# A change to a kernel

A Trainium2 kernel in Tile for eight cores. Each change is traced through the code before it is run; then its result is given, and at the end why.

## The inputs

From the reference program:

~~~python
kernel_name = 'mk_seq_preln_d1_jaxref_r2_58f5d5'
~~~

The reference program's inputs, by name, type and shape, before any split over the cores:

~~~text
L0_attn_hidden_states: bfloat16 [4, 1024, 1024]
L0_attn_Wq: bfloat16 [1024, 1024]
L0_attn_bq: bfloat16 [1024]
L0_attn_Wk: bfloat16 [1024, 1024]
L0_attn_bk: bfloat16 [1024]
L0_attn_Wv: bfloat16 [1024, 1024]
L0_attn_bv: bfloat16 [1024]
L0_ffn_weight: bfloat16 [1024, 1024]
L0_ffn_scale_weight: bfloat16 [1024]
L0_ffn_bias: bfloat16 [1024]
~~~

## The kernel

This version passes the check below.

~~~python
import concourse.bass as bass
from concourse import mybir
from concourse.masks import make_identity
from concourse.kernels.custom_comms.mesh import (
    tile_mesh_allgather_device,
    tile_mesh_alltoall_device,
)
F32 = mybir.dt.float32
BF = mybir.dt.bfloat16
ALU = mybir.AluOpType
ACT = mybir.ActivationFunctionType
AX = mybir.AxisListType
GROUP = [list(range(8))]
HEADS = ("core_b", "hbm")
def input_shard_spec():
    return {
        "L0_attn_hidden_states": ("core_a", None, None),
        "L0_attn_Wq": (None, HEADS),
        "L0_attn_Wk": (None, HEADS),
        "L0_attn_Wv": (None, HEADS),
        "L0_attn_bq": (HEADS,),
        "L0_attn_bk": (HEADS,),
        "L0_attn_bv": (HEADS,),
    }
def kernel(tc, ins, outs):
    nc = tc.nc
    x = ins["L0_attn_hidden_states"]
    out = outs[0]
    P = 128
    with (
        tc.sbuf_pool(name="const", bufs=1) as cp,
        tc.sbuf_pool(name="work", bufs=1) as wp,
        tc.sbuf_pool(name="stream", bufs=3) as sp,
        tc.psum_pool(name="psum", bufs=2) as pp,
    ):
        def ps(tag, shape, dt, bufs):
            return pp.tile(shape, dt, name=tag, tag=tag, bufs=bufs)
        ident = cp.tile([P, P], BF, name="ident")
        make_identity(nc, ident[:])
        blk1 = cp.tile([P, 2, 2, 8], BF, name="blk1")
        nc.vector.memset(blk1[:], 0.0)
        for p in range(2):
            for m in range(2):
                for s in range(2):
                    c = 4 * p + 2 * m + s
                    nc.vector.memset(blk1[64 * s : 64 * s + 64, p, m, c : c + 1], 1.0)
        iota1 = cp.tile([P, 64], BF, name="iota1")
        nc.gpsimd.iota(iota1[:], pattern=[[1, 64]], base=1, channel_multiplier=0,
                       allow_small_or_imprecise_dtypes=True)
        mhalf = cp.tile([P, 8], F32, name="mhalf")
        nc.vector.memset(mhalf[:], -0.5)
        W = {}
        for k in "qkv":
            W[k] = cp.tile([P, 8, 256], BF, name="w" + k)
        def load_w(k):
            nc.scalar.dma_start(out=W[k][:], in_=ins["L0_attn_W" + k].rearrange("(a p) c -> p a c", p=P))
        def load_x(p, t):
            xx = sp.tile([P, 1024], BF, name="xt", tag="xt", bufs=4)
            nc.sync.dma_start(out=xx[:], in_=x[p, t * P : (t + 1) * P, :])
            return xx
        xt0 = [load_x(0, t) for t in range(4)]
        load_w("q")
        brow = cp.tile([P, 2, 2], BF, name="brow")
        with nc.allow_non_contiguous_dma(reason="small bias columns"):
            nc.scalar.dma_start(out=brow[:, 0, :], in_=ins["L0_attn_bq"].rearrange("(m p) -> p m", p=P))
            nc.scalar.dma_start(out=brow[:, 1, :], in_=ins["L0_attn_bk"].rearrange("(m p) -> p m", p=P))
        bcol = cp.tile([P, 2, 2], F32, name="bcol")
        nc.vector.tensor_copy(bcol[:], brow[:])
        load_w("k")
        load_w("v")
        pid = nc.sync.partition_id()
        col0 = (pid % 4) * 256
        bvb = cp.tile([P, 256], BF, name="bvb")
        fbb = cp.tile([P, 1024], BF, name="fbb")
        scl_b = cp.tile([P, 8], BF, name="scl_b")
        scl = cp.tile([P, 8], F32, name="scl")
        def layer_norm(src, dst):
            st = sp.tile([P, 2, 6], F32, name="st")
            for c in range(2):
                nc.vector.bn_stats(st[:, c, :], src[:, c * 512 : (c + 1) * 512])
            mv = sp.tile([P, 2], F32, name="mv")
            nc.vector.bn_aggr(mv[:], st[:])
            rs2 = sp.tile([P, 1], F32, name="rs2")
            nc.vector.tensor_scalar(mv[:, 1:2], mv[:, 1:2], 1e-5, None, op0=ALU.add)
            nc.gpsimd.tensor_tensor(rs2[:], mv[:, 1:2], mhalf[:, 0:1], op=ALU.pow)
            nc.vector.tensor_scalar(dst, src, mv[:, 0:1], rs2[:, 0:1], op0=ALU.subtract, op1=ALU.mult)
        def transpose8(src, dst3, eng):
            tp = ps("tp", [P, 8, P], BF, 2)
            for a in range(8):
                nc.tensor.transpose(tp[:, a, :], src[:, a * P : (a + 1) * P], ident[:])
            if eng == 0:
                nc.vector.tensor_copy(dst3, tp[:])
            else:
                nc.scalar.copy(dst3, tp[:])
        pts = [cp.tile([P, 8, 256], BF, name=f"pt{i}") for i in range(2)]
        for t in pts:
            nc.gpsimd.memset(t[64:128, 0, 0:128], 0.0)
            nc.gpsimd.memset(t[0:64, 0, 128:256], 0.0)
        QA = cp.tile([65, 4, 1024], BF, name="QA")
        KA = cp.tile([65, 4, 1024], BF, name="KA")
        nc.gpsimd.memset(KA[64:65, :, :], 1.0)
        VAs = [cp.tile([P, 8, 4, 65], BF, name=f"VA{i}") for i in range(2)]
        for t in VAs:
            nc.gpsimd.memset(t[:, :, :, 64:65], 1.0)
        gblk = [cp.tile([P, P], BF, name=f"gblk{i}") for i in range(2)]
        for t in gblk:
            nc.gpsimd.memset(t[:], 0.0)
        def vkeys(j):
            return slice(j * P - 64, j * P + 64)
        def big(name):
            return sp.tile([P, 8, 1024], BF, name=name, tag="big", bufs=2)
        xnT = [None, None]
        QT = [wp.tile([P, 2, 1024], BF, name=f"QT{i}") for i in range(2)]
        KT = [wp.tile([P, 2, 1024], BF, name=f"KT{i}") for i in range(2)]
        ul = [wp.tile([P, 8, 256], BF, name=f"ul{i}") for i in range(2)]
        q2s = [None, None]
        nmx = [wp.tile([P, 4, 8], BF, name=f"nmx{i}") for i in range(2)]
        def ln_x(p):
            xnT[p] = big(f"xnT{p}")
            for t in range(8):
                xx = xt0[t] if p == 0 and t < 4 else load_x(p, t)
                xn = sp.tile([P, 1024], BF, name="xn", tag="xn", bufs=2)
                layer_norm(xx[:], xn[:])
                transpose8(xn[:], xnT[p][:, :, t * P : (t + 1) * P], 1)
        def proj(p, k, bi, dst):
            for n in range(2):
                for m in range(2):
                    acc = ps("mm", [P, 512], F32, 2)
                    for a in range(8):
                        nc.tensor.matmul(acc[:], W[k][:, a, m * P : (m + 1) * P],
                                         xnT[p][:, a, n * 512 : (n + 1) * 512], start=a == 0, stop=a == 7)
                    d = slice(n * 512, (n + 1) * 512)
                    nc.scalar.activation(dst[:, m, d], acc[:], ACT.Identity, bias=bcol[:, bi, m : m + 1])
                    if k == "q":
                        nc.scalar.activation(q2s[p][:, m, d], acc[:], ACT.Square, bias=bcol[:, bi, m : m + 1])
        def do_q(p):
            q2s[p] = sp.tile([P, 2, 1024], BF, name="q2", tag="t4", bufs=3)
            proj(p, "q", 0, QT[p])
        def qa(p):
            for s in range(2):
                nc.sync.dma_start(out=QA[0:64, s::2, :], in_=QT[p][64 * s : 64 * s + 64, :, :])
        def do_k(p):
            proj(p, "k", 1, KT[p])
        def ka(p):
            for s in range(2):
                nc.sync.dma_start(out=KA[0:64, s::2, :], in_=KT[p][64 * s : 64 * s + 64, :, :])
        def do_v(p):
            for j in range(8):
                acc = ps("mm", [P, 512], F32, 2)
                for a in range(8):
                    if j == 0:
                        for s in range(2):
                            nc.tensor.matmul(acc[64 * s : 64 * s + 64, 0:256], xnT[p][:, a, 960 * s : 960 * s + 64],
                                             W["v"][:, a, :], start=a == 0, stop=a == 7)
                    else:
                        nc.tensor.matmul(acc[:, 0:256], xnT[p][:, a, vkeys(j)], W["v"][:, a, :],
                                         start=a == 0, stop=a == 7)
                nc.scalar.copy(VAs[p][:, j, :, 0:64], acc[:, 0:256].rearrange("p (h d) -> p h d", d=64))
        def pass1(p):
            for m in range(2):
                for i in range(4):
                    accs = [ps("sc", [P, 512], F32, 3) for _ in range(2)]
                    for bb in range(2):
                        b = 2 * i + bb
                        for s in range(2):
                            q = QT[p][64 * s : 64 * s + 64, m, b * P : (b + 1) * P]
                            o = accs[s][:, bb * 256 : (bb + 1) * 256]
                            kk = KT[p][64 * s : 64 * s + 64, m, :]
                            if b == 0:
                                nc.tensor.matmul(o[:, 64:256], q, kk[:, 0:192], start=True, stop=True)
                                nc.tensor.matmul(o[:, 0:64], q, kk[:, 0:64], start=True, stop=True)
                            elif b == 7:
                                nc.tensor.matmul(o[:, 0:192], q, kk[:, 832:1024], start=True, stop=True)
                                nc.tensor.matmul(o[:, 192:256], q, kk[:, 960:1024], start=True, stop=True)
                            else:
                                nc.tensor.matmul(o, q, kk[:, b * P - 64 : b * P + 192], start=True, stop=True)
                    for s in range(2):
                        nc.vector.tensor_reduce(nmx[p][:, 2 * m + s, 2 * i : 2 * i + 2],
                                                accs[s][:].rearrange("p (b k) -> p b k", k=256),
                                                axis=AX.X, op=ALU.max, negate=True)
        def maxrow(p):
            for m in range(2):
                tpm = ps("tp", [P, 8, P], BF, 2)
                nc.tensor.transpose(tpm[0:16, 0, :], nmx[p][:, 2 * m : 2 * m + 2, :].rearrange("p h b -> p (h b)"),
                                    ident[:])
                nmT = sp.tile([16, P], BF, name="nmT", bufs=2)
                nc.vector.tensor_copy(nmT[:], tpm[0:16, 0, :])
                nc.sync.dma_start(out=QA[64:65, 2 * m : 2 * m + 2, :].rearrange("o h (b q) -> o (h b) q", q=P),
                                  in_=nmT[:])
        def pass2(p):
            VA = VAs[p]
            for h in range(4):
                pt = pts[h % 2]
                for i in range(4):
                    acc = ps("sc", [P, 512], F32, 3)
                    for jj in range(2):
                        j = 2 * i + jj
                        o = acc[:, jj * 256 : (jj + 1) * 256]
                        if j == 0:
                            for s in range(2):
                                nc.tensor.matmul(o[64 * s : 64 * s + 64, s * P : (s + 1) * P],
                                                 KA[:, h, 960 * s : 960 * s + 64], QA[:, h, 896 * s : 896 * s + P],
                                                 start=True, stop=True)
                        else:
                            nc.tensor.matmul(o, KA[:, h, vkeys(j)], QA[:, h, (j - 1) * P : (j + 1) * P],
                                             start=True, stop=True)
                    if i == 0:
                        nc.scalar.activation(pt[0:64, 0, 0:128], acc[0:64, 0:128], ACT.Exp, scale=0.125)
                        nc.scalar.activation(pt[64:128, 0, 128:256], acc[64:128, 128:256], ACT.Exp, scale=0.125)
                        nc.scalar.activation(pt[:, 1, :], acc[:, 256:512], ACT.Exp, scale=0.125)
                    else:
                        nc.scalar.activation(pt[:, 2 * i : 2 * i + 2, :].rearrange("p a k -> p (a k)"), acc[:],
                                             ACT.Exp, scale=0.125)
                for i in range(2):
                    pv = ps("pv", [P, 4, 65], F32, 1)
                    for bb in range(4):
                        b = 4 * i + bb
                        nc.tensor.matmul(pv[:, bb, :], pt[:, b, (0 if b == 0 else 128) : (128 if b == 0 else 256)],
                                         VA[:, b, h, :], start=True, stop=False)
                        j = (b + 1) % 8
                        hs = 128 if b == 7 else 0
                        nc.tensor.matmul(pv[:, bb, :], pt[:, j, hs : hs + 128], VA[:, j, h, :], start=False, stop=True)
                    rv = sp.tile([P, 4, 1], F32, name="rv")
                    nc.vector.reciprocal(rv[:], pv[:, :, 64:65])
                    nc.vector.tensor_tensor(ul[p][:, 4 * i : 4 * i + 4, h * 64 : h * 64 + 64], pv[:, :, 0:64],
                                            rv[:].to_broadcast([P, 4, 64]), op=ALU.mult)
        def norms():
            n2 = wp.tile([8, 1024], F32, name="n2")
            for n in range(2):
                acc = ps("mm", [P, 512], F32, 2)
                for p in range(2):
                    for m in range(2):
                        nc.tensor.matmul(acc[0:8, :], blk1[:, p, m, :], q2s[p][:, m, n * 512 : (n + 1) * 512],
                                         start=p == 0 and m == 0, stop=p == 1 and m == 1)
                nc.scalar.copy(n2[:, n * 512 : (n + 1) * 512], acc[0:8, :])
            return n2
        def topk(n2):
            m8 = wp.tile([8, 64], F32, name="m8")
            nw = [sp.tile([8, 1024], F32, name="nw", tag="t4", bufs=3) for i in range(2)]
            src = n2
            for r in range(8):
                nc.vector.max(m8[:, r * 8 : r * 8 + 8], src[:])
                if r < 7:
                    nc.vector.match_replace(nw[r % 2][:], m8[:, r * 8 : r * 8 + 8], src[:], -1.0)
                    src = nw[r % 2]
            mask = nw[0]
            nc.vector.tensor_scalar(mask[:], n2[:], m8[:, 61:62], None, op0=ALU.is_ge)
            nc.vector.memset(mask[:, 0:1], 1.0)
            nc.vector.memset(mask[:, 1023:1024], 1.0)
            rank = nw[1]
            nc.vector.tensor_tensor_scan(rank[:], mask[:], mask[:], 0.0, op0=ALU.add, op1=ALU.max)
            nc.vector.scalar_tensor_tensor(mask[:], rank[:], 64.0, mask[:], op0=ALU.is_le, op1=ALU.mult)
            rk = wp.tile([8, 1024], BF, name="rk")
            nc.vector.tensor_tensor(rk[:], rank[:], mask[:], op=ALU.mult)
            tpr = ps("tp", [P, 8, P], BF, 2)
            for b in range(8):
                nc.tensor.transpose(tpr[:, b, 0:8], rk[:, b * P : (b + 1) * P], ident[0:8, 0:8])
            rkT = wp.tile([P, 2, 8, 4, 1], BF, name="rkT")
            nc.vector.tensor_copy(rkT[:, :, :, :, 0], tpr[:, :, 0:8].rearrange("p b (u h) -> p u b h", h=4))
            nmk = wp.tile([P, 2, 8, 4, 1], BF, name="nmk")
            nc.vector.tensor_scalar(nmk[:], rkT[:], 0.0, None, op0=ALU.is_equal)
            return rkT, nmk
        def onehot(p):
            S = wp.tile([P, 8, 4, 64], BF, name=f"S{p}")
            for b in range(8):
                nc.vector.tensor_tensor(S[:, b], rkT[:, p, b].to_broadcast([P, 4, 64]),
                                        iota1[:].unsqueeze(1).to_broadcast([P, 4, 64]), op=ALU.is_equal)
            return S
        def global_a(p, S):
            gout = []
            for m in range(2):
                tpq = ps("tp", [P, 8, P], BF, 2)
                for b in range(8):
                    nc.tensor.transpose(tpq[:, b, :], QT[p][:, m, b * P : (b + 1) * P], ident[:])
                Qk = sp.tile([P, 8, P], BF, name="Qk", bufs=1)
                nc.scalar.copy(Qk[:], tpq[:])
                tps = ps("tp", [P, 8, P], BF, 2)
                for b in range(8):
                    nc.tensor.transpose(tps[:, b, :], S[:, b, 2 * m : 2 * m + 2, :].rearrange("p h g -> p (h g)"),
                                        ident[:])
                ST = sp.tile([P, 8, P], BF, name="ST", bufs=4)
                nc.scalar.copy(ST[:], tps[:])
                qg = ps("mm", [P, 512], F32, 2)
                for b in range(8):
                    nc.tensor.matmul(qg[:, 0:128], Qk[:, b, :],
                                     S[:, b, 2 * m : 2 * m + 2, :].rearrange("p h g -> p (h g)"),
                                     start=b == 0, stop=b == 7)
                QgT = sp.tile([P, 64], BF, name="QgT", bufs=2)
                for s in range(2):
                    nc.scalar.copy(QgT[64 * s : 64 * s + 64, :], qg[64 * s : 64 * s + 64, 64 * s : 64 * s + 64])
                gm = sp.tile([P, 2], F32, name="gm", bufs=2)
                accs = []
                for n in range(2):
                    acc = ps("sc", [P, 512], F32, 3)
                    accs.append(acc)
                    for s in range(2):
                        hp = slice(64 * s, 64 * s + 64)
                        nc.tensor.matmul(acc[hp, :], QgT[hp, :], KT[p][hp, m, n * 512 : (n + 1) * 512],
                                         start=True, stop=True)
                    nc.vector.tensor_reduce(gm[:, n : n + 1], acc[:], axis=AX.X, op=ALU.max)
                gb = sp.tile([P, 1], F32, name="gb", bufs=2)
                nc.vector.tensor_tensor(gb[:], gm[:, 0:1], gm[:, 1:2], op=ALU.max)
                gn = sp.tile([P, 1], F32, name="gn", bufs=2)
                nc.vector.tensor_scalar(gn[:], gb[:], -0.125, None, op0=ALU.mult)
                Pg = sp.tile([P, 1024], BF, name="Pg", bufs=2)
                gs = sp.tile([P, 2], F32, name="gs", bufs=2)
                for n in range(2):
                    nc.scalar.activation(Pg[:, n * 512 : (n + 1) * 512], accs[n][:], ACT.Exp, bias=gn[:, 0:1],
                                         scale=0.125, accum_out=gs[:, n : n + 1])
                gt = sp.tile([P, 1], F32, name="gt", bufs=2)
                nc.vector.tensor_tensor(gt[:], gs[:, 0:1], gs[:, 1:2], op=ALU.add)
                gr = sp.tile([P, 1], F32, name="gr", bufs=2)
                nc.vector.reciprocal(gr[:], gt[:])
                tpg = ps("tp", [P, 8, P], BF, 2)
                for j in range(8):
                    if j == 0:
                        for s in range(2):
                            nc.tensor.transpose(tpg[64 * s : 64 * s + 64, 0, :], Pg[:, 960 * s : 960 * s + 64], ident[:])
                    else:
                        nc.tensor.transpose(tpg[:, j, :], Pg[:, vkeys(j)], ident[:])
                PgT = sp.tile([P, 8, P], BF, name="PgT", bufs=1)
                nc.vector.tensor_copy(PgT[:], tpg[:])
                gc = ps("mm", [P, 512], F32, 2)
                for j in range(8):
                    nc.tensor.matmul(gc[:, 0:128].rearrange("p (h d) -> p h d", d=64), PgT[:, j, :],
                                     VAs[p][:, j, 2 * m : 2 * m + 2, 0:64], start=j == 0, stop=j == 7)
                gb2 = gblk2[p][m]
                for s in range(2):
                    hp = slice(64 * s, 64 * s + 64)
                    nc.vector.tensor_scalar(gb2[hp, hp], gc[hp, hp], gr[hp, :], None, op0=ALU.mult)
                gout.append((ST, gb2))
            return gout
        gblk2 = [gblk, [cp.tile([P, P], BF, name=f"gblkb{i}") for i in range(2)]]
        for t in gblk2[1]:
            nc.gpsimd.memset(t[:], 0.0)
        def load_xs(p):
            xs = wp.tile([P, 8, 256], BF, name=f"xs{p}")
            nc.sync.dma_start(out=xs[:], in_=x[p].rearrange("(b t) c -> t b c", t=P)[:, :, bass.ds(col0, 256)])
            return xs
        def addb(xs):
            nc.gpsimd.tensor_tensor(xs[:], xs[:], bvb[:].unsqueeze(1).to_broadcast([P, 8, 256]), op=ALU.add)
        def combine(p, xsb, gout):
            ux = ul[p][:].rearrange("p b (h d) -> p b h d", d=64)
            snd = sp.tile([P, 8, 256], BF, name="snd", tag="snd", bufs=1)
            for i in range(2):
                for b in range(4 * i, 4 * i + 4):
                    nc.gpsimd.tensor_tensor(ux[:, b], ux[:, b], nmk[:, p, b].to_broadcast([P, 4, 64]), op=ALU.mult)
                bs = slice(4 * i, 4 * i + 4)
                nc.gpsimd.tensor_tensor(ul[p][:, bs, :], ul[p][:, bs, :], xsb[:, bs, :], op=ALU.add)
                for m in range(2):
                    ST, gb2 = gout[m]
                    sc = ps("mm", [P, 512], F32, 2)
                    for bb in range(4):
                        nc.tensor.matmul(sc[:, bb * P : (bb + 1) * P], ST[:, 4 * i + bb, :], gb2[:],
                                         start=True, stop=True)
                    nc.vector.tensor_tensor(snd[:, bs, m * P : (m + 1) * P],
                                            sc[:].rearrange("p (b f) -> p b f", f=P),
                                            ul[p][:, bs, m * P : (m + 1) * P], op=ALU.add)
            rcv = sp.tile([P, 8, 256], BF, name="rcv", tag="rcv", bufs=1)
            tile_mesh_alltoall_device(tc, rcv[:], snd[:], replica_groups=GROUP)
            return rcv
        def prep_w():
            wT = big("wT")
            for o in range(8):
                wn = sp.tile([P, 1024], BF, name="wn", tag="wn", bufs=2)
                nc.scalar.dma_start(out=wn[:], in_=ins["L0_ffn_weight"][o * P : (o + 1) * P, :])
                nc.gpsimd.tensor_scalar(wn[:], wn[:], scl[:, o : o + 1], 0.0, op0=ALU.mult, op1=ALU.add)
                transpose8(wn[:], wT[:, :, o * P : (o + 1) * P], 1)
            return wT
        def ffn(p, rcv):
            for j in range(2):
                x1 = rcv[:, 4 * j : 4 * j + 4, :].rearrange("p r f -> p (r f)")
                xn2 = sp.tile([P, 1024], BF, name="xn2", bufs=1)
                layer_norm(x1, xn2[:])
                x2T = sp.tile([P, 8, P], BF, name="x2T", bufs=2)
                transpose8(xn2[:], x2T[:], 1)
                x1b = sp.tile([P, 1024], F32, name="x1b", tag="t4", bufs=3)
                nc.gpsimd.tensor_tensor(x1b[:], x1, fbb[:], op=ALU.add)
                ob = sp.tile([P, 1024], BF, name="ob", bufs=2)
                for hf in range(2):
                    acc = ps("mm", [P, 512], F32, 2)
                    hs = slice(hf * 512, (hf + 1) * 512)
                    for a in range(8):
                        nc.tensor.matmul(acc[:], x2T[:, a, :], wT[:, a, hs], start=a == 0, stop=a == 7)
                    nc.vector.tensor_tensor(ob[:, hs], acc[:], x1b[:, hs], op=ALU.add)
                every = big("every")
                tile_mesh_allgather_device(tc, every[:], ob[:], "R P F -> S P R F", replica_groups=GROUP)
                nc.sync.dma_start(out=out[2 * j + p].rearrange("(r t) c -> t r c", t=P), in_=every[:])
        with tc.manual_schedule(engines={mybir.EngineType.Pool, mybir.EngineType.SP}):
            ln_x(0)
            do_q(0)
            qa(0)
            do_k(0)
            ka(0)
            do_v(0)
            with nc.allow_non_contiguous_dma(reason="scale columns"):
                nc.scalar.dma_start(out=scl_b[:], in_=ins["L0_ffn_scale_weight"].rearrange("(a p) -> p a", p=P))
            nc.scalar.dma_start(out=bvb[:], in_=ins["L0_attn_bv"][:].partition_broadcast(P))
            nc.scalar.dma_start(out=fbb[:], in_=ins["L0_ffn_bias"][:].partition_broadcast(P))
            ln_x(1)
            do_q(1)
            n2 = norms()
            pass1(0)
            maxrow(0)
            rkT, nmk = topk(n2)
            do_k(1)
            do_v(1)
            nc.vector.tensor_copy(scl[:], scl_b[:])
            xs = [load_xs(p) for p in range(2)]
            for p in range(2):
                addb(xs[p])
            pass2(0)
            wT = prep_w()
            qa(1)
            ka(1)
            S0 = onehot(0)
            g0 = global_a(0, S0)
            rcv0 = combine(0, xs[0], g0)
            pass1(1)
            maxrow(1)
            S1 = onehot(1)
            g1 = global_a(1, S1)
            ffn(0, rcv0)
            pass2(1)
            rcv1 = combine(1, xs[1], g1)
            ffn(1, rcv1)
~~~

## The check

Each version is built for the chip and then run in the instruction-level simulator with its race detector on. The run must end, and the outputs must be finite and agree with the reference within bounds. A version can fail by a data race, a semaphore race, a deadlock, NaN or inf, wrong values, a read of memory that it has not written, or a refusal by the build. The simulator fills memory that was never written with NaN and refuses most reads of bytes that still belong to an earlier tile. Tile gives a tile its slot at its first write; tiles of one tag take their slots in the order in which the code first writes them, while other ready work may be reordered; a deadlock over slots is found when the kernel is built. The race detector takes semaphore waits and drains, with what follows from them, as order. Queue order serves between TensorE's matmuls and transposes, except in the row-tile case below; on another engine it does not order a compute instruction's write after an earlier compute instruction's read, whatever the distance. It also counts as data races, when nothing orders them, two engines on one PSUM bank and 32-partition quadrant, reads included; two matmuls from different row tiles of one tiling mode into one bank and quadrant; and two Pool instructions in which different Q7 cores both read or both write the same 16 partitions, the cores being counted from each operand's start partition. A wait on an engine's compute instruction covers its earlier compute instructions. Most reads of SBUF or PSUM bytes last written under another tensor's name are refused, padding included.

## Change 1, to the kernel above

~~~diff
--- before.py
+++ after.py
@@ -32,18 +32,25 @@
         tc.sbuf_pool(name="work", bufs=1) as wp,
         tc.sbuf_pool(name="stream", bufs=3) as sp,
         tc.psum_pool(name="psum", bufs=2) as pp,
+        tc.tile_pool(name="dram", bufs=1, space=bass.MemoryType.DRAM) as dp,
     ):
         def ps(tag, shape, dt, bufs):
             return pp.tile(shape, dt, name=tag, tag=tag, bufs=bufs)
         ident = cp.tile([P, P], BF, name="ident")
         make_identity(nc, ident[:])
-        blk1 = cp.tile([P, 2, 2, 8], BF, name="blk1")
-        nc.vector.memset(blk1[:], 0.0)
-        for p in range(2):
-            for m in range(2):
-                for s in range(2):
-                    c = 4 * p + 2 * m + s
-                    nc.vector.memset(blk1[64 * s : 64 * s + 64, p, m, c : c + 1], 1.0)
+        strip = cp.tile([P, 64], BF, name="strip")
+        nc.vector.memset(strip[:], 0.0)
+        for s in range(2):
+            nc.vector.memset(strip[64 * s : 64 * s + 64, 31 + s : 32 + s], 1.0)
+        pfx = cp.tile([32, 32], BF, name="pfx")
+        nc.vector.memset(pfx[:], 0.0)
+        for c in (8, 16, 24):
+            nc.vector.tensor_tensor(pfx[:, c:32], pfx[:, c:32], ident[0:32, 0 : 32 - c], op=ALU.add)
+        forced = cp.tile([32, 256], F32, name="forced")
+        nc.vector.memset(forced[:], 0.0)
+        nc.vector.memset(forced[:, 255:256], 1.0)
+        nc.vector.memset(forced[0:24, 255:256], 0.0)
+        nc.vector.memset(forced[0:8, 0:1], 1.0)
         iota1 = cp.tile([P, 64], BF, name="iota1")
         nc.gpsimd.iota(iota1[:], pattern=[[1, 64]], base=1, channel_multiplier=0,
                        allow_small_or_imprecise_dtypes=True)
@@ -122,8 +129,9 @@
                 xn = sp.tile([P, 1024], BF, name="xn", tag="xn", bufs=2)
                 layer_norm(xx[:], xn[:])
                 transpose8(xn[:], xnT[p][:, :, t * P : (t + 1) * P], 1)
-        def proj(p, k, bi, dst):
-            for n in range(2):
+                yield
+        def proj(p, k, bi, dst, halves=(0, 1)):
+            for n in halves:
                 for m in range(2):
                     acc = ps("mm", [P, 512], F32, 2)
                     for a in range(8):
@@ -133,14 +141,16 @@
                     nc.scalar.activation(dst[:, m, d], acc[:], ACT.Identity, bias=bcol[:, bi, m : m + 1])
                     if k == "q":
                         nc.scalar.activation(q2s[p][:, m, d], acc[:], ACT.Square, bias=bcol[:, bi, m : m + 1])
-        def do_q(p):
+                    yield
+        def alloc_q2(p):
             q2s[p] = sp.tile([P, 2, 1024], BF, name="q2", tag="t4", bufs=3)
-            proj(p, "q", 0, QT[p])
+        def do_q(p, halves=(0, 1)):
+            return proj(p, "q", 0, QT[p], halves)
         def qa(p):
             for s in range(2):
                 nc.sync.dma_start(out=QA[0:64, s::2, :], in_=QT[p][64 * s : 64 * s + 64, :, :])
         def do_k(p):
-            proj(p, "k", 1, KT[p])
+            return proj(p, "k", 1, KT[p])
         def ka(p):
             for s in range(2):
                 nc.sync.dma_start(out=KA[0:64, s::2, :], in_=KT[p][64 * s : 64 * s + 64, :, :])
@@ -156,10 +166,11 @@
                         nc.tensor.matmul(acc[:, 0:256], xnT[p][:, a, vkeys(j)], W["v"][:, a, :],
                                          start=a == 0, stop=a == 7)
                 nc.scalar.copy(VAs[p][:, j, :, 0:64], acc[:, 0:256].rearrange("p (h d) -> p h d", d=64))
+                yield
         def pass1(p):
             for m in range(2):
                 for i in range(4):
-                    accs = [ps("sc", [P, 512], F32, 3) for _ in range(2)]
+                    accs = [ps("sc", [P, 512], F32, 2), ps("gs", [P, 512], F32, 2)]
                     for bb in range(2):
                         b = 2 * i + bb
                         for s in range(2):
@@ -178,21 +189,26 @@
                         nc.vector.tensor_reduce(nmx[p][:, 2 * m + s, 2 * i : 2 * i + 2],
                                                 accs[s][:].rearrange("p (b k) -> p b k", k=256),
                                                 axis=AX.X, op=ALU.max, negate=True)
-        def maxrow(p):
+                    yield
+                maxrow(p, m)
+        def maxrow(p, m):
+            tpm = ps("tp", [P, 8, P], BF, 2)
+            nc.tensor.transpose(tpm[0:16, 0, :], nmx[p][:, 2 * m : 2 * m + 2, :].rearrange("p h b -> p (h b)"),
+                                ident[:])
+            nmT = sp.tile([16, P], BF, name="nmT", bufs=4)
+            nc.vector.tensor_copy(nmT[:], tpm[0:16, 0, :])
+            nmTs[p, m] = nmT
+        nmTs = {}
+        def put_max(p):
             for m in range(2):
-                tpm = ps("tp", [P, 8, P], BF, 2)
-                nc.tensor.transpose(tpm[0:16, 0, :], nmx[p][:, 2 * m : 2 * m + 2, :].rearrange("p h b -> p (h b)"),
-                                    ident[:])
-                nmT = sp.tile([16, P], BF, name="nmT", bufs=2)
-                nc.vector.tensor_copy(nmT[:], tpm[0:16, 0, :])
                 nc.sync.dma_start(out=QA[64:65, 2 * m : 2 * m + 2, :].rearrange("o h (b q) -> o (h b) q", q=P),
-                                  in_=nmT[:])
+                                  in_=nmTs[p, m][:])
         def pass2(p):
             VA = VAs[p]
             for h in range(4):
                 pt = pts[h % 2]
                 for i in range(4):
-                    acc = ps("sc", [P, 512], F32, 3)
+                    acc = ps("sc", [P, 512], F32, 2)
                     for jj in range(2):
                         j = 2 * i + jj
                         o = acc[:, jj * 256 : (jj + 1) * 256]
@@ -211,8 +227,11 @@
                     else:
                         nc.scalar.activation(pt[:, 2 * i : 2 * i + 2, :].rearrange("p a k -> p (a k)"), acc[:],
                                              ACT.Exp, scale=0.125)
+                    if i % 2:
+                        yield
                 for i in range(2):
-                    pv = ps("pv", [P, 4, 65], F32, 1)
+                    pvb = ps("mm", [P, 512], F32, 2)
+                    pv = pvb[:, 0:260].rearrange("p (b d) -> p b d", d=65)
                     for bb in range(4):
                         b = 4 * i + bb
                         nc.tensor.matmul(pv[:, bb, :], pt[:, b, (0 if b == 0 else 128) : (128 if b == 0 else 256)],
@@ -222,133 +241,165 @@
                         nc.tensor.matmul(pv[:, bb, :], pt[:, j, hs : hs + 128], VA[:, j, h, :], start=False, stop=True)
                     rv = sp.tile([P, 4, 1], F32, name="rv")
                     nc.vector.reciprocal(rv[:], pv[:, :, 64:65])
+                    nc.vector.tensor_tensor(rv[:], rv[:], nmk[:, p, 4 * i : 4 * i + 4, h], op=ALU.mult)
                     nc.vector.tensor_tensor(ul[p][:, 4 * i : 4 * i + 4, h * 64 : h * 64 + 64], pv[:, :, 0:64],
                                             rv[:].to_broadcast([P, 4, 64]), op=ALU.mult)
+                    yield
+                if h % 2:
+                    hs = slice((h // 2) * P, (h // 2 + 1) * P)
+                    nc.gpsimd.tensor_tensor(ul[p][:, :, hs], ul[p][:, :, hs], xs[p][:, :, hs], op=ALU.add)
         def norms():
-            n2 = wp.tile([8, 1024], F32, name="n2")
-            for n in range(2):
-                acc = ps("mm", [P, 512], F32, 2)
-                for p in range(2):
-                    for m in range(2):
-                        nc.tensor.matmul(acc[0:8, :], blk1[:, p, m, :], q2s[p][:, m, n * 512 : (n + 1) * 512],
-                                         start=p == 0 and m == 0, stop=p == 1 and m == 1)
-                nc.scalar.copy(n2[:, n * 512 : (n + 1) * 512], acc[0:8, :])
+            n2 = wp.tile([32, 256], F32, name="n2")
+            acc = ps("mm", [P, 512], F32, 2)
+            k = 0
+            for p in range(2):
+                for m in range(2):
+                    for c in range(4):
+                        o = 8 * c + 4 * p + 2 * m
+                        nc.tensor.matmul(acc[0:32, 0:256], strip[:, 31 - o : 63 - o],
+                                         q2s[p][:, m, c * 256 : (c + 1) * 256], start=k == 0, stop=k == 15)
+                        k += 1
+            nc.scalar.copy(n2[:], acc[0:32, 0:256])
             return n2
+        cdram = dp.tile([32, 64], F32, name="cdram")
+        rkT = wp.tile([P, 2, 8, 4, 1], BF, name="rkT")
+        nmk = wp.tile([P, 2, 8, 4, 1], F32, name="nmk")
         def topk(n2):
-            m8 = wp.tile([8, 64], F32, name="m8")
-            nw = [sp.tile([8, 1024], F32, name="nw", tag="t4", bufs=3) for i in range(2)]
-            src = n2
-            for r in range(8):
-                nc.vector.max(m8[:, r * 8 : r * 8 + 8], src[:])
-                if r < 7:
-                    nc.vector.match_replace(nw[r % 2][:], m8[:, r * 8 : r * 8 + 8], src[:], -1.0)
-                    src = nw[r % 2]
+            nw = [wp.tile([32, 256], F32, name=f"nw{i}") for i in range(2)]
+            def rounds(src, dst):
+                for r in range(8):
+                    nc.vector.max(dst[:, r * 8 : r * 8 + 8], src[:])
+                    if r < 7:
+                        nc.vector.match_replace(nw[r % 2][:], dst[:, r * 8 : r * 8 + 8], src[:], -1.0)
+                        src = nw[r % 2]
+                    yield
+            c64 = wp.tile([32, 64], F32, name="c64")
+            yield from rounds(n2, c64)
+            nc.sync.dma_start(out=cdram[:], in_=c64[:])
+            cand = wp.tile([32, 256], F32, name="cand")
+            for c in range(4):
+                (nc.sync if c % 2 else nc.scalar).dma_start(
+                    out=cand[8 * c : 8 * c + 8, :].rearrange("r (c k) -> r c k", k=64),
+                    in_=cdram[:].rearrange("(c r) k -> r c k", r=8))
+            for _ in range(9):
+                yield
+            m8 = wp.tile([32, 64], F32, name="m8")
+            yield from rounds(cand, m8)
             mask = nw[0]
-            nc.vector.tensor_scalar(mask[:], n2[:], m8[:, 61:62], None, op0=ALU.is_ge)
-            nc.vector.memset(mask[:, 0:1], 1.0)
-            nc.vector.memset(mask[:, 1023:1024], 1.0)
+            nc.vector.scalar_tensor_tensor(mask[:], n2[:], m8[:, 61:62], forced[:], op0=ALU.is_ge, op1=ALU.max)
             rank = nw[1]
             nc.vector.tensor_tensor_scan(rank[:], mask[:], mask[:], 0.0, op0=ALU.add, op1=ALU.max)
-            nc.vector.scalar_tensor_tensor(mask[:], rank[:], 64.0, mask[:], op0=ALU.is_le, op1=ALU.mult)
-            rk = wp.tile([8, 1024], BF, name="rk")
-            nc.vector.tensor_tensor(rk[:], rank[:], mask[:], op=ALU.mult)
+            cnt = wp.tile([32, 1], BF, name="cnt")
+            nc.vector.tensor_copy(cnt[:], rank[:, 255:256])
+            acc = ps("mm", [P, 512], F32, 2)
+            nc.tensor.matmul(acc[0:32, 0:1], pfx[:], cnt[:], start=True, stop=True)
+            off = wp.tile([32, 1], F32, name="off")
+            nc.vector.tensor_copy(off[:], acc[0:32, 0:1])
+            nc.vector.scalar_tensor_tensor(rank[:], rank[:], off[:, 0:1], mask[:], op0=ALU.add, op1=ALU.mult)
+            rk = wp.tile([32, 256], BF, name="rk")
+            nc.vector.scalar_tensor_tensor(rk[:], rank[:], 64.0, rank[:], op0=ALU.is_le, op1=ALU.mult)
             tpr = ps("tp", [P, 8, P], BF, 2)
+            for f in range(2):
+                nc.tensor.transpose(tpr[:, f, 0:32], rk[:, f * P : (f + 1) * P], ident[0:32, 0:32])
+            for p in range(2):
+                nc.vector.tensor_copy(rkT[:, p, :, :, 0].rearrange("q (c f) h -> q f c h", f=2),
+                                      tpr[:, 0:2, 0:32].rearrange("q f (c u h) -> q u f c h", u=2, h=4)[:, p])
+            nc.vector.tensor_scalar(nmk[:], rkT[:], 0.0, None, op0=ALU.is_equal)
+            yield
+        Ss = [wp.tile([P, 8, 4, 64], BF, name=f"S{p}") for p in range(2)]
+        def onehot(p):
             for b in range(8):
-                nc.tensor.transpose(tpr[:, b, 0:8], rk[:, b * P : (b + 1) * P], ident[0:8, 0:8])
-            rkT = wp.tile([P, 2, 8, 4, 1], BF, name="rkT")
-            nc.vector.tensor_copy(rkT[:, :, :, :, 0], tpr[:, :, 0:8].rearrange("p b (u h) -> p u b h", h=4))
-            nmk = wp.tile([P, 2, 8, 4, 1], BF, name="nmk")
-            nc.vector.tensor_scalar(nmk[:], rkT[:], 0.0, None, op0=ALU.is_equal)
-            return rkT, nmk
-        def onehot(p):
-            S = wp.tile([P, 8, 4, 64], BF, name=f"S{p}")
+                nc.vector.tensor_tensor(Ss[p][:, b], rkT[:, p, b].to_broadcast([P, 4, 64]),
+                                        iota1[:].unsqueeze(1).to_broadcast([P, 4, 64]), op=ALU.is_equal)
+        STs = {}
+        def qtok(p, m):
+            tpq = ps("tp", [P, 8, P], BF, 2)
             for b in range(8):
-                nc.vector.tensor_tensor(S[:, b], rkT[:, p, b].to_broadcast([P, 4, 64]),
-                                        iota1[:].unsqueeze(1).to_broadcast([P, 4, 64]), op=ALU.is_equal)
-            return S
-        def global_a(p, S):
-            gout = []
-            for m in range(2):
-                tpq = ps("tp", [P, 8, P], BF, 2)
-                for b in range(8):
-                    nc.tensor.transpose(tpq[:, b, :], QT[p][:, m, b * P : (b + 1) * P], ident[:])
-                Qk = sp.tile([P, 8, P], BF, name="Qk", bufs=1)
-                nc.scalar.copy(Qk[:], tpq[:])
-                tps = ps("tp", [P, 8, P], BF, 2)
-                for b in range(8):
-                    nc.tensor.transpose(tps[:, b, :], S[:, b, 2 * m : 2 * m + 2, :].rearrange("p h g -> p (h g)"),
-                                        ident[:])
-                ST = sp.tile([P, 8, P], BF, name="ST", bufs=4)
-                nc.scalar.copy(ST[:], tps[:])
-                qg = ps("mm", [P, 512], F32, 2)
-                for b in range(8):
-                    nc.tensor.matmul(qg[:, 0:128], Qk[:, b, :],
-                                     S[:, b, 2 * m : 2 * m + 2, :].rearrange("p h g -> p (h g)"),
-                                     start=b == 0, stop=b == 7)
-                QgT = sp.tile([P, 64], BF, name="QgT", bufs=2)
-                for s in range(2):
-                    nc.scalar.copy(QgT[64 * s : 64 * s + 64, :], qg[64 * s : 64 * s + 64, 64 * s : 64 * s + 64])
-                gm = sp.tile([P, 2], F32, name="gm", bufs=2)
-                accs = []
-                for n in range(2):
-                    acc = ps("sc", [P, 512], F32, 3)
-                    accs.append(acc)
-                    for s in range(2):
-                        hp = slice(64 * s, 64 * s + 64)
-                        nc.tensor.matmul(acc[hp, :], QgT[hp, :], KT[p][hp, m, n * 512 : (n + 1) * 512],
-                                         start=True, stop=True)
-                    nc.vector.tensor_reduce(gm[:, n : n + 1], acc[:], axis=AX.X, op=ALU.max)
-                gb = sp.tile([P, 1], F32, name="gb", bufs=2)
-                nc.vector.tensor_tensor(gb[:], gm[:, 0:1], gm[:, 1:2], op=ALU.max)
-                gn = sp.tile([P, 1], F32, name="gn", bufs=2)
-                nc.vector.tensor_scalar(gn[:], gb[:], -0.125, None, op0=ALU.mult)
-                Pg = sp.tile([P, 1024], BF, name="Pg", bufs=2)
-                gs = sp.tile([P, 2], F32, name="gs", bufs=2)
-                for n in range(2):
-                    nc.scalar.activation(Pg[:, n * 512 : (n + 1) * 512], accs[n][:], ACT.Exp, bias=gn[:, 0:1],
-                                         scale=0.125, accum_out=gs[:, n : n + 1])
-                gt = sp.tile([P, 1], F32, name="gt", bufs=2)
-                nc.vector.tensor_tensor(gt[:], gs[:, 0:1], gs[:, 1:2], op=ALU.add)
-                gr = sp.tile([P, 1], F32, name="gr", bufs=2)
-                nc.vector.reciprocal(gr[:], gt[:])
-                tpg = ps("tp", [P, 8, P], BF, 2)
-                for j in range(8):
-                    if j == 0:
-                        for s in range(2):
-                            nc.tensor.transpose(tpg[64 * s : 64 * s + 64, 0, :], Pg[:, 960 * s : 960 * s + 64], ident[:])
-                    else:
-                        nc.tensor.transpose(tpg[:, j, :], Pg[:, vkeys(j)], ident[:])
-                PgT = sp.tile([P, 8, P], BF, name="PgT", bufs=1)
-                nc.vector.tensor_copy(PgT[:], tpg[:])
-                gc = ps("mm", [P, 512], F32, 2)
-                for j in range(8):
-                    nc.tensor.matmul(gc[:, 0:128].rearrange("p (h d) -> p h d", d=64), PgT[:, j, :],
-                                     VAs[p][:, j, 2 * m : 2 * m + 2, 0:64], start=j == 0, stop=j == 7)
-                gb2 = gblk2[p][m]
+                nc.tensor.transpose(tpq[:, b, :], QT[p][:, m, b * P : (b + 1) * P], ident[:])
+            Qk = sp.tile([P, 8, P], BF, name="Qk", bufs=2)
+            nc.scalar.copy(Qk[:], tpq[:])
+            return Qk
+        def global_a(p, m):
+            S = Ss[p]
+            Qk = qtok(p, m)
+            yield
+            qg = ps("mm", [P, 512], F32, 2)
+            for b in range(8):
+                nc.tensor.matmul(qg[:, 0:128], Qk[:, b, :],
+                                 S[:, b, 2 * m : 2 * m + 2, :].rearrange("p h g -> p (h g)"),
+                                 start=b == 0, stop=b == 7)
+            QgT = sp.tile([P, 64], BF, name="QgT", bufs=2)
+            for s in range(2):
+                nc.vector.tensor_copy(QgT[64 * s : 64 * s + 64, :], qg[64 * s : 64 * s + 64, 64 * s : 64 * s + 64])
+            yield
+            gm = sp.tile([P, 2], F32, name="gm", bufs=2)
+            accs = []
+            for n in range(2):
+                acc = ps("gs", [P, 512], F32, 2)
+                accs.append(acc)
                 for s in range(2):
                     hp = slice(64 * s, 64 * s + 64)
-                    nc.vector.tensor_scalar(gb2[hp, hp], gc[hp, hp], gr[hp, :], None, op0=ALU.mult)
-                gout.append((ST, gb2))
-            return gout
+                    nc.tensor.matmul(acc[hp, :], QgT[hp, :], KT[p][hp, m, n * 512 : (n + 1) * 512],
+                                     start=True, stop=True)
+                nc.vector.tensor_reduce(gm[:, n : n + 1], acc[:], axis=AX.X, op=ALU.max)
+            gn = sp.tile([P, 1], F32, name="gn", bufs=2)
+            nc.vector.tensor_scalar(gn[:], gm[:, 0:1], gm[:, 1:2], -0.125, op0=ALU.max, op1=ALU.mult)
+            yield
+            tps = ps("tp", [P, 8, P], BF, 2)
+            for b in range(8):
+                nc.tensor.transpose(tps[:, b, :], S[:, b, 2 * m : 2 * m + 2, :].rearrange("p h g -> p (h g)"),
+                                    ident[:])
+            ST = sp.tile([P, 8, P], BF, name="ST", bufs=4)
+            nc.scalar.copy(ST[:], tps[:])
+            yield
+            Pg = sp.tile([P, 1024], BF, name="Pg", bufs=2)
+            gs = sp.tile([P, 2], F32, name="gs", bufs=2)
+            for n in range(2):
+                nc.scalar.activation(Pg[:, n * 512 : (n + 1) * 512], accs[n][:], ACT.Exp, bias=gn[:, 0:1],
+                                     scale=0.125, accum_out=gs[:, n : n + 1])
+            gt = sp.tile([P, 1], F32, name="gt", bufs=2)
+            nc.vector.tensor_tensor(gt[:], gs[:, 0:1], gs[:, 1:2], op=ALU.add)
+            gr = sp.tile([P, 1], F32, name="gr", bufs=2)
+            nc.vector.reciprocal(gr[:], gt[:])
+            yield
+            tpg = ps("tp", [P, 8, P], BF, 2)
+            for j in range(8):
+                if j == 0:
+                    for s in range(2):
+                        nc.tensor.transpose(tpg[64 * s : 64 * s + 64, 0, :], Pg[:, 960 * s : 960 * s + 64], ident[:])
+                else:
+                    nc.tensor.transpose(tpg[:, j, :], Pg[:, vkeys(j)], ident[:])
+            PgT = sp.tile([P, 8, P], BF, name="PgT", bufs=2)
+            nc.vector.tensor_copy(PgT[:], tpg[:])
+            yield
+            gc = ps("mm", [P, 512], F32, 2)
+            for j in range(8):
+                nc.tensor.matmul(gc[:, 0:128].rearrange("p (h d) -> p h d", d=64), PgT[:, j, :],
+                                 VAs[p][:, j, 2 * m : 2 * m + 2, 0:64], start=j == 0, stop=j == 7)
+            gb2 = gblk2[p][m]
+            for s in range(2):
+                hp = slice(64 * s, 64 * s + 64)
+                nc.vector.tensor_scalar(gb2[hp, hp], gc[hp, hp], gr[hp, :], None, op0=ALU.mult)
+            STs[p, m] = (ST, gb2)
+            yield
         gblk2 = [gblk, [cp.tile([P, P], BF, name=f"gblkb{i}") for i in range(2)]]
         for t in gblk2[1]:
             nc.gpsimd.memset(t[:], 0.0)
+        xs = [wp.tile([P, 8, 256], BF, name=f"xs{p}") for p in range(2)]
         def load_xs(p):
-            xs = wp.tile([P, 8, 256], BF, name=f"xs{p}")
-            nc.sync.dma_start(out=xs[:], in_=x[p].rearrange("(b t) c -> t b c", t=P)[:, :, bass.ds(col0, 256)])
-            return xs
-        def addb(xs):
-            nc.gpsimd.tensor_tensor(xs[:], xs[:], bvb[:].unsqueeze(1).to_broadcast([P, 8, 256]), op=ALU.add)
-        def combine(p, xsb, gout):
-            ux = ul[p][:].rearrange("p b (h d) -> p b h d", d=64)
-            snd = sp.tile([P, 8, 256], BF, name="snd", tag="snd", bufs=1)
-            for i in range(2):
-                for b in range(4 * i, 4 * i + 4):
-                    nc.gpsimd.tensor_tensor(ux[:, b], ux[:, b], nmk[:, p, b].to_broadcast([P, 4, 64]), op=ALU.mult)
-                bs = slice(4 * i, 4 * i + 4)
-                nc.gpsimd.tensor_tensor(ul[p][:, bs, :], ul[p][:, bs, :], xsb[:, bs, :], op=ALU.add)
-                for m in range(2):
-                    ST, gb2 = gout[m]
+            nc.sync.dma_start(out=xs[p][:], in_=x[p].rearrange("(b t) c -> t b c", t=P)[:, :, bass.ds(col0, 256)])
+        def addb(p):
+            for b in range(0, 8, 2):
+                nc.gpsimd.tensor_tensor(xs[p][:, b : b + 2], xs[p][:, b : b + 2],
+                                        bvb[:].unsqueeze(1).to_broadcast([P, 2, 256]), op=ALU.add)
+                yield
+        rcvs = [None, None]
+        def combine(p):
+            snd = sp.tile([P, 8, 256], BF, name="snd", tag="snd", bufs=2)
+            for m in range(2):
+                for i in range(2):
+                    bs = slice(4 * i, 4 * i + 4)
+                    ST, gb2 = STs[p, m]
                     sc = ps("mm", [P, 512], F32, 2)
                     for bb in range(4):
                         nc.tensor.matmul(sc[:, bb * P : (bb + 1) * P], ST[:, 4 * i + bb, :], gb2[:],
@@ -356,23 +407,24 @@
                     nc.vector.tensor_tensor(snd[:, bs, m * P : (m + 1) * P],
                                             sc[:].rearrange("p (b f) -> p b f", f=P),
                                             ul[p][:, bs, m * P : (m + 1) * P], op=ALU.add)
-            rcv = sp.tile([P, 8, 256], BF, name="rcv", tag="rcv", bufs=1)
+            rcv = sp.tile([P, 8, 256], BF, name="rcv", tag="rcv", bufs=2)
             tile_mesh_alltoall_device(tc, rcv[:], snd[:], replica_groups=GROUP)
-            return rcv
+            rcvs[p] = rcv
         def prep_w():
-            wT = big("wT")
             for o in range(8):
                 wn = sp.tile([P, 1024], BF, name="wn", tag="wn", bufs=2)
                 nc.scalar.dma_start(out=wn[:], in_=ins["L0_ffn_weight"][o * P : (o + 1) * P, :])
                 nc.gpsimd.tensor_scalar(wn[:], wn[:], scl[:, o : o + 1], 0.0, op0=ALU.mult, op1=ALU.add)
                 transpose8(wn[:], wT[:, :, o * P : (o + 1) * P], 1)
-            return wT
-        def ffn(p, rcv):
+                yield
+        def ffn(p):
+            rcv = rcvs[p]
             for j in range(2):
                 x1 = rcv[:, 4 * j : 4 * j + 4, :].rearrange("p r f -> p (r f)")
                 xn2 = sp.tile([P, 1024], BF, name="xn2", bufs=1)
                 layer_norm(x1, xn2[:])
                 x2T = sp.tile([P, 8, P], BF, name="x2T", bufs=2)
+                yield
                 transpose8(xn2[:], x2T[:], 1)
                 x1b = sp.tile([P, 1024], F32, name="x1b", tag="t4", bufs=3)
                 nc.gpsimd.tensor_tensor(x1b[:], x1, fbb[:], op=ALU.add)
@@ -383,44 +435,55 @@
                     for a in range(8):
                         nc.tensor.matmul(acc[:], x2T[:, a, :], wT[:, a, hs], start=a == 0, stop=a == 7)
                     nc.vector.tensor_tensor(ob[:, hs], acc[:], x1b[:, hs], op=ALU.add)
+                    yield
                 every = big("every")
                 tile_mesh_allgather_device(tc, every[:], ob[:], "R P F -> S P R F", replica_groups=GROUP)
                 nc.sync.dma_start(out=out[2 * j + p].rearrange("(r t) c -> t r c", t=P), in_=every[:])
-        with tc.manual_schedule(engines={mybir.EngineType.Pool, mybir.EngineType.SP}):
-            ln_x(0)
-            do_q(0)
-            qa(0)
-            do_k(0)
-            ka(0)
-            do_v(0)
+                yield
+        def run(*gens):
+            gens = [iter(g) for g in gens]
+            while gens:
+                for g in list(gens):
+                    if next(g, END) is END:
+                        gens.remove(g)
+        def chain(*gens):
+            for g in gens:
+                yield from g
+        def call(f, *a):
+            f(*a)
+            yield
+        END = object()
+        def late_loads():
             with nc.allow_non_contiguous_dma(reason="scale columns"):
                 nc.scalar.dma_start(out=scl_b[:], in_=ins["L0_ffn_scale_weight"].rearrange("(a p) -> p a", p=P))
             nc.scalar.dma_start(out=bvb[:], in_=ins["L0_attn_bv"][:].partition_broadcast(P))
             nc.scalar.dma_start(out=fbb[:], in_=ins["L0_ffn_bias"][:].partition_broadcast(P))
-            ln_x(1)
-            do_q(1)
+        with tc.manual_schedule(engines={mybir.EngineType.Pool, mybir.EngineType.SP}):
+            g = ln_x(0)
+            alloc_q2(0)
+            for _ in range(4):
+                next(g)
+            run(g, chain(do_q(0, (0,))))
+            run(do_q(0, (1,)))
+            qa(0)
+            late_loads()
+            run(ln_x(1), chain(do_k(0), call(ka, 0), do_v(0)))
+            alloc_q2(1)
+            run(do_q(1))
             n2 = norms()
-            pass1(0)
-            maxrow(0)
-            rkT, nmk = topk(n2)
-            do_k(1)
-            do_v(1)
             nc.vector.tensor_copy(scl[:], scl_b[:])
-            xs = [load_xs(p) for p in range(2)]
             for p in range(2):
-                addb(xs[p])
-            pass2(0)
-            wT = prep_w()
+                load_xs(p)
+            wT = big("wT")
+            run(topk(n2), chain(pass1(0), call(put_max, 0), pass1(1)), chain(do_k(1), do_v(1)),
+                chain(addb(0), addb(1), prep_w()))
+            for p in range(2):
+                onehot(p)
+            run(pass2(0), global_a(0, 0), global_a(0, 1))
             qa(1)
             ka(1)
-            S0 = onehot(0)
-            g0 = global_a(0, S0)
-            rcv0 = combine(0, xs[0], g0)
-            pass1(1)
-            maxrow(1)
-            S1 = onehot(1)
-            g1 = global_a(1, S1)
-            ffn(0, rcv0)
-            pass2(1)
-            rcv1 = combine(1, xs[1], g1)
-            ffn(1, rcv1)
+            put_max(1)
+            combine(0)
+            run(pass2(1), global_a(1, 0), global_a(1, 1))
+            run(ffn(0), call(combine, 1))
+            run(ffn(1))
~~~

### Trace

1. Hunks in order.
 - A DRAM pool `dp` is added; `blk1` becomes `strip`, `pfx`, `forced`.
 - `ln_x`, `proj`, `do_v`, `pass1`, `pass2`, `topk`, `global_a`, `addb`, `prep_w` and `ffn` become generators; `alloc_q2` is split from `do_q`.
 - `pass1` takes tags `sc` (2) and `gs` (2); `pass2` puts `pv` in `mm`; `nmT` has 4 buffers, and `put_max` is separate.
 - `norms` and `topk` work on `[32, 256]`, through `cdram` and `cand`.
 - `nmk` is F32 and multiplies `rv`; Pool adds `xs` inside `pass2`.
 - `Qk`, `PgT`, `snd`, `rcv` get two buffers.
 - `run` and `chain` interleave the generators.

2. Do the norm rows land correctly? `strip` has ones at column 31 for partitions 0-63 and column 32 for 64-127. The slice `31 - o : 63 - o` puts them at output rows o and o+1. First trip: o=0, slice 31:63. Middle: c=1, p=1, m=0 gives o=12. Last: o=30, slice 1:33, inside 64 columns. One group of 16 matmuls starts only at k=0, all on `acc[0:32, 0:256]`, so every later matmul meets set bits and adds. Other rows receive zeros. Row 8c+4p+2m+s holds chunk c of head 4p+2m+s.

3. Is the split top-k equal to the old one? Each chunk row keeps its best 64 of 256. `cand[8c+r]` receives the four rows of head r, for all four c, so all 32 rows are written and column 61 of `m8` is the 62nd largest overall. The set of 62 cannot need more than 64 from one chunk. `forced` is 1 at rows 0-7 column 0 and rows 24-31 column 255, which are tokens 0 and 1023. This agrees with the removed memsets.

4. Rank offsets: `pfx[k, n]` is 1 for n-k of 8, 16 or 24, so the product sums the counts of earlier chunks of the same head. Counts are at most 256, exact in bf16. `(rank + off) * mask`, then `(<= 64) * rank`, gives the old `rk`. In the transposes, column 8c+4p+h of block f goes to block 2c+f, the token block c*256+f*128. `tpr[:, 0:2, 0:32]` is all written. Each access has a partition and three free dims.

5. Could `cand` read `cdram` before it lands? The store is on SP, two of the loads on ACT. `cdram` is a pool tile, so its write and reads are tracked and the loads wait for the store's semaphore. The Trainium skill's DMA page says same-queue DMAs are not ordered without a completion wait, so that wait matters for the SP loads too; it exists through the tile dependency.

6. PSUM: `tp` 2, `mm` 2, `sc` 2, `gs` 2 make eight banks, one per tile; `pvb` is 512 fp32, one bank. In `pass1`, s=0 (row tile 0) goes to `sc` and s=1 (row tile 64) to `gs`, so the two row tiles never share a bank. In `global_a` one `gs` bank takes both row tiles, but on partitions 0-63 and 64-127, different quadrants. Reuse between the two forms waits on the vector reduce or the ACT exp. The four `pv` groups in a bank run one after another on disjoint columns, and a later start clears bits, not data (the PSUM page of the Trainium skill).

7. Does the lockstep of `global_a(0, 0)` and `global_a(0, 1)` deadlock on `gs`? Both write two tiles in round 3 with two slots, while the first generator's exps come in round 5. So the second's first `gs` matmul waits for an instruction later in the code. That exp needs the first generator's `accs`, `gm`, `gn` and a `Pg` slot. `gm`, `gn` and `Pg` have two slots and the first generator precedes in each. None of these needs the second's matmul. PE, ACT and DVE are not in `manual_schedule`, so they may pass the blocked work. Order in `tp` is Qk, Qk, ST, ST, tpg, tpg; order in `mm` places both `gc` late, and neither feeds the awaited exp. `pass2` uses `sc` and `mm` with no need of a later tile. No cycle.

8. The first run: `ln_x(0)` has advanced through t=0..3 before `do_q(0, (0,))`, which reads columns 0:512; the half 512:1024 follows after t=7. In the big run, `do_k(1)` ends in round 4 and `pass1(1)` starts only after `pass1(0)`, so `KT[1]` is written earlier in code. `topk` reaches `tpr` after more than 25 yields; its `tp` tile follows short-lived ones.

9. Fixed-order queues. SP: `cdram` store, its loads, `put_max(0)`; then `qa(1)`, `ka(1)`, `put_max(1)`, after all of `pass2(0)`. Nothing earlier waits on these. `nmT` is made four times with four slots, so `nmTs[1, m]` stays held safely. Pool: `addb` and `prep_w` precede the `pass2` adds, whose inputs come from earlier code. In the last runs the second all-to-all is issued after the first layer norm of `ffn(0)`, the same order on every core; `snd` and `rcv` use separate slots. The collective's inner lines are not printed.

10. Values: `rv * nmk[:, p, 4i:4i+4, h]` matches `[P, 4, 1]`, both F32. After h=1 and h=3 Pool adds 128 columns of `xs`, covering the two heads finished. `combine` therefore adds only the global part. `nmk` is complete because `topk`'s run ended first.

11. SBUF bytes per partition. const: 256+128+64+1024+128+32+12288+24+512+2048+48+8192+16384+8320+1024 = 50472. work: QT, KT and ul 24576, S and xs 16384, nmx 128, top-k tiles about 5512, total about 46600. stream: xt 8192, big 32768, xn 4096, t4 12288, nmT 1024, Qk 4096, ST 8192, Pg 4096, PgT 4096, snd 8192, rcv 8192, wn 4096, xn2 2048, x2T 4096, ob 4096 = 109568, with roughly 1000 of padded small tiles. The sum is near 207600, against about 208 KiB. About 5 KiB remains, unless the collectives stage in SBUF, which is not shown.

12. Slot tags: `t4` now holds only two `q2` tiles and then `x1b`, released by `norms`. `big`: `wT` takes the slot of `xnT0`, dead after `do_v(0)`; the first `every` takes that of `xnT1`.

13. No certain fault emerges. The riskiest access is the second generator's `gs` matmul, closed by the exps reading `accs[n]` without any dependence on it. Remaining doubt is the space margin and the back-to-back all-to-alls. The forecast is a pass.

Verdict before the run: it passes the check (chance of passing: 77 in 100).

### Result

The version passed the check.

## Why change 1 passed

A near version deadlocked:

~~~text
concourse.bass_interp.DeadlockException: Deadlock detected!
Tile rcv_2006 (needed by I-2008, InstRemoteDMABroadcastHostgenTriggerAnt from custom_comms/mesh.py::135) is waiting for a slot of tag 'rcv' (without tag= or offset=, a tile's tag is its name) of pool 'stream' (bufs=1); all of that tag's slots are held by rcv_1628.
If the tiles on a line above must be live at the same time, raise bufs= for their tag or give some of them another tag.
Core 0, ins I-2009, InstRegisterAlu from custom_comms/mesh.py::135 deadlocked waiting for instruction I-2008, InstRemoteDMABroadcastHostgenTriggerAnt from custom_comms/mesh.py::135 to start in instruction I-2009
[cut]
~~~

From that version to this one:

~~~diff
--- before.py
+++ after.py
@@ -396,5 +396,5 @@
         rcvs = [None, None]
         def combine(p):
-            snd = sp.tile([P, 8, 256], BF, name="snd", tag="snd", bufs=1)
+            snd = sp.tile([P, 8, 256], BF, name="snd", tag="snd", bufs=2)
             for m in range(2):
                 for i in range(2):
@@ -408,5 +408,5 @@
                                             sc[:].rearrange("p (b f) -> p b f", f=P),
                                             ul[p][:, bs, m * P : (m + 1) * P], op=ALU.add)
-            rcv = sp.tile([P, 8, 256], BF, name="rcv", tag="rcv", bufs=1)
+            rcv = sp.tile([P, 8, 256], BF, name="rcv", tag="rcv", bufs=2)
             tile_mesh_alltoall_device(tc, rcv[:], snd[:], replica_groups=GROUP)
             rcvs[p] = rcv
~~~

The place where this could most easily break is the tail, `run(ffn(0), call(combine, 1))`. `run` takes one step of each generator in turn. `ffn(0)` first traces `layer_norm(x1, xn2[:])` for j=0 and yields; then the whole of `combine(1)` is traced, its `rcv` and all-to-all included; only afterwards come `x1b` for j=0 and all of j=1, which still read `rcvs[0]`. Both `rcv` tiles must therefore be live at once, and `rcv = sp.tile([P, 8, 256], BF, name="rcv", tag="rcv", bufs=2)` gives them two slots.

The near version had `bufs=1`. Its message says that `rcv_2006`, needed by the trigger I-2008 of the all-to-all, waits for the slot held by `rcv_1628`, likely the tile of `combine(0)`. That slot is freed only after reads traced later. Pool is under `manual_schedule`, so its `x1b` add, which reads `x1`, likely stands behind that trigger in fixed order: a cycle. The rule comes from the message and from the code's order.

The kernel before the change also had `bufs=1`, but `ffn(0, rcv0)` stood wholly before `combine(1, ...)`, which protected it. `snd` also went to two slots; the message does not name it.

On a chip. No chip run of this version is shown, and a pass in the simulator leaves that open.

The trace in hindsight. The forecast was right. Step 9 holds the deciding fact, "`snd` and `rcv` use separate slots", but passes over it in a clause; it never says that `ffn(0)` still reads the first `rcv` after `combine(1)` is traced. Step 13 named the `gs` matmul as riskiest, while the shown failure was over `rcv`. Step 8 is false in "more than 25 yields": `topk` yields 8, 9 and 8 times before `tpr`, exactly 25; nothing turns on it. Step 9's collective and step 11's staging rested on unprinted lines; the pass settles that space sufficed and the back-to-back all-to-alls run in the simulator.

To carry over. When a change interleaves stages that ran one after another, check each tag's buffers against the reads traced after the next tile of that tag is first written, above all where an engine under `manual_schedule` must issue both.
